# A change to a kernel

A Trainium2 kernel in raw Bass. Each change is traced through the code before it is run; then its result is given, and at the end why.

## The inputs

The reference program's inputs, by name, type and shape:

~~~text
x: float32 [4, 512, 512]
ctx_512: float32 [4, 512, 128]
L0_xattn_q_norm_w: float32 [512]
L0_xattn_k_norm_w: float32 [128]
L0_xattn_w_out: float32 [512, 512]
L0_ffn_W_router: float32 [512, 8]
L0_ffn_W_gate: float32 [512, 1376]
L0_ffn_W_up: float32 [512, 1376]
L0_ffn_W_down: float32 [1376, 512]
L0_ffn_sA_gate: float32 [512, 8]
L0_ffn_sB_gate: float32 [8, 1376]
L0_ffn_sA_up: float32 [512, 8]
L0_ffn_sB_up: float32 [8, 1376]
L0_ffn_sA_down: float32 [1376, 8]
L0_ffn_sB_down: float32 [8, 512]
L0_ffn_A_gate: float32 [8, 512, 8]
L0_ffn_B_gate: float32 [8, 8, 1376]
L0_ffn_A_up: float32 [8, 512, 8]
L0_ffn_B_up: float32 [8, 8, 1376]
L0_ffn_A_down: float32 [8, 1376, 8]
L0_ffn_B_down: float32 [8, 8, 512]
L0_ffn_expert_bias: float32 [8]
L1_xattn_W_k: float32 [128, 128]
L1_xattn_b_k: float32 [128]
L1_xattn_ln_gamma: float32 [512]
L1_xattn_ln_beta: float32 [512]
L1_ffn_router_w: float32 [64, 512]
L1_ffn_w_gate: float32 [64, 512, 192]
L1_ffn_w_up: float32 [64, 512, 192]
L1_ffn_w_down: float32 [64, 192, 512]
~~~

## The kernel

This version passes the check below. Parts that the changes do not touch are left out, as marked.

~~~python
import concourse.bass as bass
from concourse import mybir
F32 = mybir.dt.float32
F32R = mybir.dt.float32r
BF16 = mybir.dt.bfloat16
U32 = mybir.dt.uint32
ALU = mybir.AluOpType
ACT = mybir.ActivationFunctionType
AX = mybir.AxisListType.X
P = 128
B, T, C = 4, 512, 512
NT = T // P
KC = C // P
H, G = 16, 4
HPG = H // G
HD = C // H
CKV = G * HD
# ... lines 18 to 32 left out
E1, K1, F1, CAP = 64, 8, 192, 128
FR, CH = F1 - P, C // 2
EDOWN, EREST = KC * 2 * F1, KC * 2 * F1 + C
ECOLS = EREST + CH
NTOK = B * T
SB, GE = 8, 8
SA = CAP // SB
# ... lines 40 to 42 left out
FAR = 1024.0
# ... lines 44 to 47 left out
HROW = C + E1
ABSENT = -3.0e38
EPS_LN, EPS_RMS, EPS_SIM = 1e-5, 1e-5, 1e-6
class Chain:
    def __init__(self, engine, sem, per, base=0):
        self.engine, self.sem, self.per, self.base, self.n = engine, sem, per, base, 0
# ... lines 54 to 57 left out
    def post(self, instruction):
        self.n += 1
        instruction.then_inc(self.sem, 1)
        return self.n
    def need(self, n):
        self.engine.wait_ge(self.sem, self.base + n)
    def end(self):
        assert self.n == self.per, (self.sem, self.n, self.per)
def build(nc, x, ctx_in, w, out, hx, acc):
# ... lines 67 to 78 left out
    PS = nc.alloc_psum_tensor("PS", [P, 8 * 512], F32)
    def bank(i, a=0, b=512, parts=P):
        return PS[0:parts, i * 512 + a:i * 512 + b]
    projected = PS[:, 2 * 512:4 * 512].rearrange("p (t c) -> p t c", t=NT)[:, :, 0:PJ]
    ident = sb("ident", [P, P])
# ... lines 84 to 87 left out
    IDX = sb("IDX", [P, E1], U32)
    before = sb("before", [P, P], BF16)
    ones = sb("ones", [P, P], BF16)
    steps_of = sb("steps_of", [P, SA + SB])
    numbers = sb("numbers", [P, 3])
    same = sb("same", [P, GE])
    SLOTS = sb("SLOTS", [P, C])
    TAKEN = sb("TAKEN", [P, E1])
    AT = sb("AT", [P, NT, E1])
    MK = sb("MK", [P, NT, E1], BF16)
# ... lines 98 to 124 left out
    rw = sb("rw", [P, KC, E1])
    low_rows = sb("low_rows", [P, 1])
    X = sb("X", [P, NT, C])
# ... lines 128 to 132 left out
    KV = sb("KV", [P, NT, CKV])
    ST6 = sb("ST6", [P, NT, 6])
    MV = sb("MV", [P, NT, 2])
    sm = [sb(f"sm{i}", [P, NT]) for i in range(6)]
    COV = sb("COV", [P, P])
    one = sb("one", [P, 1])
    key_sum, key_shift = sb("key_sum", [P, 1]), sb("key_shift", [P, 1])
    XN = sb("XN", [P, NT, C])
# ... lines 141 to 148 left out
    XW, QA, QB = XN[:, 0, :], XN[:, 1, :], XN[:, 2, :]
# ... lines 150 to 157 left out
    SSUM = sb("SSUM", [P, NT * HPG])
# ... lines 159 to 166 left out
    XTF = sb("XTF", [P, KC, T])
    Y = XN
# ... lines 169 to 201 left out
    HN = sb("HN", [P, NT, HROW])
    SCR = sb("SCR", [P, 2 * NT * E1])
    SC, SR = (SCR[:, i * NT * E1:(i + 1) * NT * E1].rearrange("p (t e) -> p t e", t=NT) for i in range(2))
    OT1 = SCR
    t8 = sb("t8", [P, NT, 8])
    nmx = sb("nmx", [P, NT])
# ... lines 208 to 213 stand in the diff
    assert place["at"] <= low_base + 2048
    place["at"] = lg_base
    LOW01 = sb("LOW01", [P, E1, SB], BF16)
# ... lines 217 to 219 left out
    SPREAD = sb("SPREAD", [P, SB, P])
# ... lines 221 to 238 left out
    HIGH4 = [sb(f"HIGH4_{t}", [P, E1, SA], BF16) for t in range(NT)]
    LOW4 = [[sb(f"LOW4_{i}_{t}", [P, E1, SB], BF16) for t in range(NT)] for i in range(3)]
    OWN = sb("OWN", [P, SB, E1])
# ... lines 242 to 256 left out
    def row(g):
        return slice(g, g + 1) if isinstance(g, int) else bass.ds(g, 1)
    def rows(ap, n):
# ... lines 260 to 266 stand in the diff
             "xn_ready xT_ps xT_hi xT_lo pj_ps sig_ready lg_ready lx_ps lx_hi lx_lo wxT_ps wxT_sb "
             "wg_hi wg_lo wd_hi wd_lo gate_ps up_ps sil_ready hid_ready hh_ready hl_ready dn_ps ha_ps "
             "ld_ready ld_hi ld_lo ffn_ps x2_ready "
# ... lines 270 to 276 stand in the diff
    scattered = [sem("scattered_even"), sem("scattered_odd")]
    acc_zeroed, combined = sem("acc_zeroed"), sem("combined")
    lists_loaded, spread_loaded, idx_ready = sem("lists_loaded"), sem("spread_loaded"), sem("idx_ready")
    expert_loaded = [sem(f"expert_loaded{s}") for s in range(NW)]
    gathered = [sem(f"gathered{s}") for s in range(NX)]
    LISTS = [(before, w["before"]), (ones, w["ones"]), (steps_of, w["steps_of"]), (numbers, w["numbers"]),
             (same, w["same"])]
    tables_loaded, setup_loaded, setup_dve, setup_act, setup_pool = (sem(n) for n in (
# ... lines 285 to 287 left out
    CONSTANTS = [(wk, w["wk"]), (low_rows, w["low_rows"]),
                 (rw, w["rw"]), (wo_raw, w["wo"]), (ac_raw, w["acat"]), (bd_raw, w["bdown"])]
    SETUP_LOADED = 16 * (len(CONSTANTS) + 4)
# ... lines 291 to 296 left out
    def alone(engine, name):
        engine.sem_inc(S["alone_" + name], 1)
# ... lines 299 to 352 left out
        def bank(self, *unit):
            return self.banks[self.at[unit] % len(self.banks)]
# ... lines 355 to 389 left out
    with nc.Block() as block:
        @block.sync
        def _(sp):
# ... lines 393 to 420 left out
            def feed(b):
                last = b == B - 1
# ... lines 423 to 438 left out
                for f in range(2, NF):
# ... lines 440 to 444 left out
                    if last and f == NF - 1:
                        sp.wait_ge(S["tile_ps"], 1 + NT * (B - 1))
                        sp.dma_start(SPREAD[:, :, :], w["spread"]).then_inc(spread_loaded, 16)
                if last:
                    sp.wait_ge(S["ffn_ps"], 1 + NT * B)
# ... lines 450 to 452 left out
                sp.wait_ge(S["x3_ready"], 1 + NT * (b + 1))
                alone(sp, "sp")
                sp.dma_start(rows(out[span(b, T), :], NT), X[:, :, :]).then_inc(S["out_stored"], 16)
            def store_rows(b):
                sp.wait_ge(S["gates_ready"], 1 + b + 1)
                alone(sp, "sp")
                sp.dma_start(rows(hx[span(b, T), :], NT), HN[:, :, :]).then_inc(S["hx_stored"], 16)
            for b in range(B - 1):
# ... lines 461 to 467 stand in the diff
            alone(sp, "sp")
            sp.dma_start(rows(gate_cols, NT), HN[:, :, C:HROW]).then_inc(S["hx_stored"], 16)
            def reload(e, s, r):
                sp.wait_ge(M["y_ps"], 1 + e + 1 - NW)
                alone(sp, "sp")
                sp.wait_ge(expert_loaded[s], 16 * r)
                alone(sp, "sp")
# ... lines 475 to 477 left out
        def _(pool):
# ... lines 479 to 483 left out
            def front_power(fb, n):
                pool.wait_ge(S["f_in"], 1 + 2 * fb + n)
                part = slice(NT, 2 * NT) if n == 1 else slice(0, NT)
                ins = pool.tensor_tensor(finv[:, part], fvar[:, part], mhalf[:, part], ALU.pow)
                ins.then_inc(S["f_out"], 1)
            def front_q(fb, t, qab=(QA, QB)):
# ... lines 490 to 492 left out
                pool.tensor_tensor(QR[:, row(t), :], qab[0].unsqueeze(1), qab[1].unsqueeze(1), ALU.add).then_inc(S["q_ready"], 1)
# ... lines 494 to 537 left out
            def ffn(b):
                last = b == B - 1
# ... lines 540 to 555 left out
                pool.tensor_tensor(KVT[:, :], KVT[:, :], gam[:, :], ALU.mult).then_inc(S["gam_ready"], 1)
# ... lines 557 to 652 left out
        def _(act):
# ... lines 654 to 689 left out
            def attention(a, turns, b):
                tail = b is not None
                def turned(g, t, n0, nh=1):
                    turns.turn(act, "P", g, t, n0, nh)
                    src = bank(turns.bank("P", g, t, n0, nh), 0, nh * (t + 1) * P)
                    src = src.rearrange("p (n j q) -> p n j q", n=nh, q=P) if nh > 1 else src.rearrange(
                        "p (j q) -> p j q", q=P)
                    act.activation(prob_T(t, n0, nh), src, ACT.Copy).then_inc(S["ring_a"], 1)
# ... lines 698 to 704 left out
                def exp_y(t):
                    act.wait_ge(S["y_ready"], 1 + NT * b + t + 1)
                    act.activation(Y[:, t, :], Y[:, t, :], ACT.Exp, bias=nmx[:, t:t + 1],
                                   accum_out=ssum[:, t:t + 1]).then_inc(S["e_ready"], 1)
# ... lines 709 to 717 left out
                for g in range(G):
# ... lines 719 to 756 left out
                    if tail and g == 0:
                        turns.turn(act, "o1")
                        act.activation(OT1[:, :], bank(turns.bank("o1")), ACT.Copy,
                                       scale=float(C) ** -0.5).then_inc(S["ring_a"], 1)
# ... lines 761 to 770 left out
            def softmax_exp(b):
                act.wait_ge(S["lgt_max"], 1 + b + 1)
                act.activation(SC[:, :, :], SC[:, :, :], ACT.Exp).then_inc(S["lgt_exp"], 1)
            def keys_values(a):
# ... lines 775 to 777 left out
                act.activation(KVT[:, :], bank(0), ACT.Identity, bias=bk_col[:, 0:1],
                               accum_out=key_sum[:, :]).then_inc(S["kv_act"], 1)
# ... lines 780 to 786 left out
            def ffn(b):
# ... lines 788 to 793 left out
                def normed(t):
                    act.activation(XN[:, t, :], X[:, t, :], ACT.Identity, bias=sm[4][:, t:t + 1],
                                   scale=sm[1][:, t:t + 1]).then_inc(S["xn_ready"], 1)
                def turned(t):
                    act.wait_ge(S["xT_ps"], 1 + NT * b + t + 1)
                    act.activation(XTH[:, :, t * P:(t + 1) * P], bank(TURNED_BANK[t]).rearrange(
                        "p (k q) -> p k q", k=KC), ACT.Copy).then_inc(S["xT_hi"], 1)
                for half, (t0, t1) in enumerate(((0, 1), (2, 3))):
# ... lines 802 to 804 left out
                    if half == 1:
                        act.wait_ge(S["cov_ps"], 1 + b + 1)
                        act.activation(COV[:, :], bank(0, 0, P), ACT.Copy, scale=1.0 / T).then_inc(S["cov_sb"], 1)
# ... lines 808 to 812 left out
                act.activation(r8[0][:, :, :], projected[:, :, 0:E0], ACT.Exp, scale=-1.0).then_inc(S["sig_ready"], 1)
                def wd_hi(slot):
                    act.activation(WHI[slot][:, WD:WSPLIT], WRAW[slot][:, WD:WSPLIT], ACT.Copy).then_inc(S["wd_hi"], 1)
# ... lines 816 to 831 left out
                for h in range(2):
                    act.wait_ge(S["lx_ps"], 1 + 2 * b + h + 1)
                    act.activation(LX1[0:RE, h, :], bank(6 + h, parts=RE), ACT.Copy).then_inc(S["lx_hi"], 1)
                    act.activation(LX2[:, h, :], bank(6 + h, parts=LRS), ACT.Copy).then_inc(S["lx_hi"], 1)
                act.wait_ge(S["wxT_ps"], 1 + b + 1)
                act.activation(WXT[:, :], bank(3, parts=LR), ACT.Copy).then_inc(S["wxT_sb"], 1)
# ... lines 838 to 844 left out
                act.activation(LDH[:, :], LD[:, :], ACT.Copy).then_inc(S["ld_hi"], 1)
            def last_tail(b):
                for t in range(NT):
# ... lines 848 to 863 stand in the diff
            keys_values(0)
            for b in range(B - 1):
                ffn(b)
                first_group(b + 1)
                attention(b + 1, ring(b + 1), b)
# ... lines 869 to 881 stand in the diff
                act.activation(XGT[u][:, :, :], bank(u).rearrange("p (k q) -> p k q", k=KC),
                               ACT.Copy).then_inc(M["xgt_sb"], 1)
            def expert_silu(e, u):
# ... lines 885 to 887 left out
            def expert_out(e, s):
# ... lines 889 to 891 left out
                act.activation(YE[s % NY][:, :].rearrange("p (h c) -> p h c", h=2),
                               PS[:, 5 * 512:7 * 512].rearrange("p (h c) -> p h c", h=2)[:, :, 0:CH], ACT.Copy).then_inc(M["y_sb"], 1)
# ... lines 894 to 906 left out
        def _(dve):
# ... lines 908 to 910 left out
            def sig(instruction, name, value):
                instruction.then_inc(S[name], 1)
                dve.wait_ge(S[name], 1 + value)
            def front_norms(fb):
                fstep.base, fstep.n = front_base(fb) if fb else 0, 0
                dve.wait_ge(S["ctx_loaded"], 16 * (fb + 1))
                alone(dve, "dve")
                for i in range(2 * NT):
                    if i == NT:
                        dve.wait_ge(S["x_loaded"], 16 * (fb + 1))
# ... lines 921 to 940 left out
                sig(dve.tensor_scalar(fvar[:, 0:NT], fsquare[:, :], EPS_RMS, None, ALU.add), "f_in", 2 * fb + 2)
# ... lines 942 to 945 left out
            def front_q(fb, t, qab=(QA, QB)):
                sc, mn = fscale[:, t:t + 1], FMV[:, NT + t, 0:1]
                def turned(dst, a0, a1, table, b0, b1):
                    return dve.scalar_tensor_tensor(out=heads(dst, b0, b1), in0=heads(XW, a0, a1), scalar=sc,
                                                    in1=table[:, t, b0:b1].unsqueeze(1).broadcast_to([P, H, b1 - b0]),
                                                    op0=ALU.mult, op1=ALU.mult)
# ... lines 952 to 956 left out
            def front_k(fb):
                groups = lambda ap, a, z: ap.rearrange("p (t g d) -> p t g d", t=NT, d=HD)[:, :, :, a:z]
                per_row = XW.rearrange("p (t c) -> p t c", t=NT)
                def turned(dst, a0, a1, table, b0, b1):
                    return dve.tensor_tensor(groups(dst, b0, b1), groups(XW, a0, a1),
                                             table[:, :, b0:b1].unsqueeze(2).broadcast_to([P, NT, G, b1 - b0]), ALU.mult)
# ... lines 963 to 981 left out
                def turned(dst, a0, a1, table, b0, b1):
                    return dve.tensor_tensor(parts(dst, b0, b1), parts(raw, a0, a1), per_tile(table, b0, b1, n), ALU.mult)
# ... lines 984 to 1034 left out
            def inverse_root(b, n):
                dve.wait_ge(S["norm_out"], 1 + NORMS * b + n)
# ... lines 1037 to 1043 left out
            def normed(b, n, dst, ready, t0=0, t1=NT):
                inverse_root(b, n)
                for t in range(t0, t1):
                    dve.tensor_scalar(dst[:, t, 0:C], X[:, t, :], MV[:, t, 0:1], sm[1][:, t:t + 1],
                                      ALU.subtract, ALU.mult).then_inc(S[ready], 1)
# ... lines 1049 to 1051 left out
                dve.tensor_tensor(X[:, t, :], bank(4 + t), X[:, t, :], ALU.add).then_inc(S["x2_ready"], 1)
            def stats_x2(b, t):
                dve.wait_ge(S["x2_ready"], 1 + NT * b + ranks_order(b).index(t) + 1)
                return step.post(dve.bn_stats(ST6[:, t, :], X[:, t, :]))
            def weighted(src, name, value):
                sig(dve.tensor_tensor(Y[:, NT - 1, :], src, OT1[:, :], ALU.mult), name, value)
            def similarity_variances(b, src, done):
                inverse_root(b, 3)
                done(dve.tensor_tensor(sm[3][:, :], src, sm[5][:, :], ALU.mult))
                step(dve.tensor_tensor(sm[2][:, :], sm[3][:, :], sm[5][:, :], ALU.mult))
                sig(dve.tensor_scalar(sm[0][:, :], sm[2][:, :], 0.0, EPS_SIM, ALU.max, ALU.add), "norm_in", NORMS * b + 4)
# ... lines 1063 to 1065 left out
            def similar(t, src):
                return dve.scalar_tensor_tensor(out=Y[:, t, :], in0=src, scalar=sm[4][:, t:t + 1], in1=bet[:, :],
                                                op0=ALU.mult, op1=ALU.add)
            def peak_y(t):
                dve.tensor_reduce(nmx[:, t:t + 1], Y[:, t, :], AX, ALU.max, negate=True).then_inc(S["y_ready"], 1)
            def divide_y(b, t0, t1):
                dve.wait_ge(S["e_ready"], 1 + NT * b + t1)
                step(dve.reciprocal(sm[2][:, t0:t1], ssum[:, t0:t1]))
            def x3(t):
                dve.scalar_tensor_tensor(out=X[:, t, :], in0=Y[:, t, :], scalar=sm[2][:, t:t + 1],
                                         in1=X[:, t, :], op0=ALU.mult, op1=ALU.add).then_inc(S["x3_ready"], 1)
            def stats_x3(b, t):
                dve.wait_ge(S["x3_ready"], 1 + NT * b + t + 1)
                return step.post(dve.bn_stats(ST6[:, t, :], X[:, t, :]))
            def attention(a, turns, b):
# ... lines 1081 to 1093 left out
                def turned(g, t, n0, nh=1):
                    turns.turn(dve, "P", g, t, n0, nh)
                    src = bank(turns.bank("P", g, t, n0, nh), 0, nh * (t + 1) * P)
                    src = src.rearrange("p (n j q) -> p n j q", n=nh, q=P) if t == 1 else src.rearrange(
                        "p (j q) -> p j q", q=P)
                    dve.tensor_copy(prob_T(t, n0, nh), src).then_inc(S["ring_d"], 1)
# ... lines 1100 to 1123 left out
                def y(t):
                    similar(t, of_ring("sim", t)).then_inc(S["ring_d"], 1)
                def peak(t):
                    turns.out(dve, "sim", t)
                    peak_y(t)
# ... lines 1129 to 1139 left out
                for g in range(G):
# ... lines 1141 to 1201 left out
                    if norm:
                        dve.wait_ge(S["hx_stored"], 16 * (b + 1))
# ... lines 1204 to 1213 left out
                    if sims:
                        y(2)
                        peak(2)
                    if soft:
                        divide_y(b, 2, 4)
                        x3(2)
# ... lines 1220 to 1225 stand in the diff
            def gates_begin(b, logits):
                step(dve.tensor_reduce(sm[2][:, :], logits, AX, ALU.max))
                sig(dve.tensor_tensor(SC[:, :, :], logits, sm[2][:, :].unsqueeze(2).broadcast_to([P, NT, E1]),
                                      ALU.subtract), "lgt_max", b + 1)
            def gates_rest(b):
                dve.wait_ge(S["lgt_exp"], 1 + b + 1)
                step(dve.tensor_reduce(sm[2][:, :], SC[:, :, :], AX, ALU.add))
# ... lines 1233 to 1243 left out
                sig(dve.tensor_scalar(MK[:, :, :], SR[:, :, :], 0.0, None, ALU.is_lt), "mk_ready", b + 1)
# ... lines 1245 to 1255 left out
            def positions(b, bk):
# ... lines 1257 to 1266 left out
            def high(t, dst):
                return dve.tensor_tensor(dst[:, :, :], AT[:, t, :].bitcast(U32).unsqueeze(2).broadcast_to([P, E1, SA]),
                                         steps_of[:, 0:SA].unsqueeze(1).broadcast_to([P, E1, SA]), ALU.is_equal)
            def low_01(t, dst):
                return dve.tensor_tensor(dst[:, :, :], SC[:, t, :].bitcast(U32).unsqueeze(2).broadcast_to([P, E1, SB]),
                                            steps_of[:, SA:SA + SB].unsqueeze(1).broadcast_to([P, E1, SB]), ALU.is_equal)
# ... lines 1273 to 1280 left out
            def list_step(b, f):
                if f == LIST_PAIRS[0] - 1:
                    dve.wait_ge(lists_loaded, 16 * len(LISTS))
                    positions(b, 3)
                if f - 2 in LIST_PAIRS:
                    fold(b, LIST_PAIRS.index(f - 2))
                if f + 1 in LIST_PAIRS:
                    q = LIST_PAIRS.index(f + 1)
                    for t in (2 * q, 2 * q + 1):
                        high(t, HIGH[t % 2]).then_inc(S["high_ready"], 1)
# ... lines 1291 to 1302 stand in the diff
                                      same[:, :].unsqueeze(1).unsqueeze(3).broadcast_to([P, E1 // GE, GE, SB]),
                                      ALU.mult), "own_ready", 1)
                dve.wait_ge(S["list_ps"], 1 + 1)
                step(dve.tensor_scalar(TAKEN[:, :], bank(5, 0, E1), 0.0, numbers[:, 0:1], ALU.is_equal, ALU.mult))
                dve.scalar_tensor_tensor(out=IDX[:, :], in0=bank(5, 0, E1), scalar=-1.0, in1=TAKEN[:, :], op0=ALU.add,
                                         op1=ALU.add).then_inc(idx_ready, 1)
            def shifts(a, n, t0, t1):
                inverse_root(a, n)
                sig(dve.scalar_tensor_tensor(out=sm[4][:, t0:t1], in0=MV[:, t0:t1, 0], scalar=-1.0, in1=sm[1][:, t0:t1],
                                             op0=ALU.mult, op1=ALU.mult), "shift_ready", 2 * a + n)
            def after_attention(a):
                def x1(t):
                    dve.wait_ge(S["op_ps"], 1 + NT * a + t + 1)
                    dve.tensor_tensor(X[:, t, :], bank(2 + t), XIN[:, t, :], ALU.add).then_inc(S["x1_ready"], 1)
# ... lines 1317 to 1319 left out
                dve.wait_ge(S["out_stored"], 16 * (a + 1))
# ... lines 1321 to 1333 left out
            def ffn(b):
                last = b == B - 1
# ... lines 1336 to 1442 left out
                sig(dve.tensor_tensor(LD[:, :], bank(2, parts=LR), WXT[:, :], ALU.mult), "ld_ready", b + 1)
                dve.wait_ge(S["ld_hi"], 1 + b + 1)
                sig(dve.tensor_tensor(LDL[:, :], LD[:, :], LDH[:, :], ALU.subtract), "ld_lo", b + 1)
# ... lines 1446 to 1485 stand in the diff
            for b in range(B - 1):
                ffn(b)
                attention(b + 1, ring(b + 1), b)
                after_attention(b + 1)
            ffn(B - 1)
            last_tail(B - 1)
# ... lines 1492 to 1517 left out
        def _(pe):
# ... lines 1519 to 1537 left out
            def ranks_out(b, t):
                sl = slice(t * P, (t + 1) * P)
                three(bank(4 + t), (LDH[:, sl], LDL[:, sl]), (bdH[:, :], bdL[:, :]), False, True,
                      skip_group_check=True).then_inc(S["ffn_ps"], 1)
            def keep_clock(bk, n):
                for _ in range(n):
                    pe.matmul(bank(bk).rearrange("p (r k) -> p r k", k=P), identb[:, :],
                              mask_qk[:, :].unsqueeze(1).broadcast_to([P, NT, P]), start=True, stop=True)
# ... lines 1546 to 1574 left out
            def attention(a, turns, b):
# ... lines 1576 to 1582 left out
                def turn(g, t, n0, nh=1):
                    first = {3: 0, 2: 4, 1: 8, 0: 12}[t]
# ... lines 1585 to 1617 left out
                def normed_T(t):
# ... lines 1619 to 1626 left out
                    mm.then_inc(S["xT4_ps"], 1)
# ... lines 1628 to 1634 left out
                def similarity(t):
                    pe.wait_ge(S["gam_ready"], 1 + b + 1)
                    turns.free(pe, "sim", t)
                    pe.matmul(bank(turns.bank("sim", t)), OT1[:, t * P:(t + 1) * P], KVT[:, :], start=True,
                              stop=True).then_inc(S["ring_ps"], 1)
                def spread():
                    turns.out(pe, "o1")
                    pe.wait_ge(S["cov_sb"], 1 + b + 1)
# ... lines 1643 to 1653 left out
                def row_T(t):
                    pe.wait_ge(S["x2_ready"], 1 + NT * b + RANKS.index(t) + 1)
                    turns.free(pe, "xT3", t)
                    bk = turns.bank("xT3", t)
                    for k in range(KC):
                        mm = pe.transpose(bank(bk, k * P, (k + 1) * P), X[:, t, k * P:(k + 1) * P], ident[:, :])
                    mm.then_inc(S["ring_ps"], 1)
                def logits():
                    pe.wait_ge(S["xT4_sb"], 1 + NT * (b + 1))
                    for t in range(NT):
                        for k in range(KC):
# ... lines 1665 to 1670 stand in the diff
                    mm.then_inc(S["ctxT_ps"], 1)
                for g in range(G):
                    scores_next(g, 2)
                    if tail and g == 0:
                        pe.wait_ge(S["x2_ready"], 1 + NT * b + 3)
# ... lines 1676 to 1718 left out
                        scores_next(g + 1, 1)
                    if tail and g == 1:
                        similarity(2)
                    if tail and g == 0:
# ... lines 1723 to 1728 stand in the diff
                def projected_out(t, k0, k1):
                    sl = slice(t * P, (t + 1) * P)
                    for k in range(k0, k1):
                        mm = three(bank(2 + t), (OTH[:, k, sl], OTL[:, k, sl]), (woH[:, k, :], woL[:, k, :]),
# ... lines 1733 to 1735 left out
                if a == 0:
                    pe.wait_ge(setup_pool, 3)
                    pe.wait_ge(setup_loaded, SETUP_LOADED)
# ... lines 1739 to 1758 left out
            def positions(b, bk):
                pe.wait_ge(S["mk_ready"], 1 + b + 1)
# ... lines 1761 to 1769 left out
            def one_hots(bk, high, low, first, last):
                for e in range(0, E1, GE):
                    mm = pe.matmul(bank(bk, e * SB, (e + GE) * SB), high[:, e:e + GE, :].rearrange("p e a -> p (e a)"),
                                   low[:, e:e + GE, :].rearrange("p e c -> p (e c)"),
                                   start=(first and e == 0), stop=last,
                                   skip_group_check=True)
                return mm
            def list_step(b, f):
# ... lines 1778 to 1781 left out
                if f in LIST_PAIRS:
# ... lines 1783 to 1787 left out
                    for t in (2 * q, 2 * q + 1):
                        pe.wait_ge(S["high_ready"], 1 + NT * b + t + 1)
                        pe.wait_ge(S["low_ready"], 1 + NT * b + t + 1)
# ... lines 1791 to 1797 stand in the diff
                keep_clock(0, 18)
                for t in range(NT):
                    pe.wait_ge(S["high_ready"], 1 + NT * b + t + 1)
                    for i in range(2):
                        pe.wait_ge(S["low_ready"], 1 + NT * b + 2 * t + i + 1)
                        mm = one_hots(7, HIGH4[t], LOW4[1 + i][t], False, i == 1 and t == NT - 1)
                    mm.then_inc(S["tile_ps"], 1)
                pe.wait_ge(spread_loaded, 16)
                pe.wait_ge(S["own_ready"], 1 + 1)
                for c in range(SB):
                    mm = pe.matmul(bank(5, 0, E1), SPREAD[:, c, :], OWN[:, c, :], start=(c == 0), stop=(c == SB - 1))
                mm.then_inc(S["list_ps"], 1)
                keep_clock(3, 22)
            def ffn(b):
                def turned(t):
                    pe.wait_ge(S["xn_ready"], 1 + NT * b + t + 1)
                    for k in range(KC):
                        mm = pe.transpose(bank(TURNED_BANK[t], k * P, (k + 1) * P), XN[:, t, k * P:(k + 1) * P],
                                          ident[:, :])
                    mm.then_inc(S["xT_ps"], 1)
# ... lines 1818 to 1830 left out
                mm.then_inc(S["cov_ps"], 1)
# ... lines 1832 to 1861 left out
                def down_first():
# ... lines 1863 to 1868 left out
                    def ranks_down(h, *w):
                        for part in w:
                            pe.matmul(bank(2, parts=LR), part[:, WAD:WAD + LR], h[:, :], start=False, stop=False,
                                      skip_group_check=True)
# ... lines 1873 to 1933 left out
                three(bank(2, parts=LR), (hi[:, WAD:WAD + LR], lo[:, WAD:WAD + LR]), (HH[slot][:, :], HL[slot][:, :]),
                      False, True, skip_group_check=True).then_inc(S["ha_ps"], 1)
                for t in range(NT):
                    sl = slice(t * P, (t + 1) * P)
                    mm = three(bank(4 + t), (HH[slot][:, sl], HL[slot][:, sl]),
                               (hi[:, WD:WD + C], lo[:, WD:WD + C]), False, False, skip_group_check=True)
                mm.then_inc(S["dn_ps"], 1)
            def last_tail(b):
                pe.wait_ge(S["ld_lo"], 1 + b + 1)
# ... lines 1943 to 1983 stand in the diff
            first_group(0)
            attention(0, ring(0), None)
            for b in range(B - 1):
# ... lines 1987 to 2014 left out
            def expert_out(e, s, r):
# ... lines 2016 to 2020 left out
                for h in range(2):
                    half = slice(h * FR, (h + 1) * FR)
# ... lines 2023 to 2028 left out
            def expert(e, s, r):
                last = isinstance(e, int) and e == E1 - 1
# ... lines 2031 to 2040 left out
def shape_constants():
# ... lines 2042 to 2062 left out
    scale = float(HD) ** -0.5
# ... lines 2064 to 2122 left out
~~~

## The check

Each version is built for the chip and then run in the instruction-level simulator with its race detector on. The run must end, and the outputs must be finite and agree with the reference within bounds. A version can fail by a data race, a semaphore race, a deadlock, NaN or inf, wrong values, a read of memory that it has not written, or a refusal by the build. The simulator fills memory that was never written with NaN and refuses most reads of bytes that still belong to an earlier tile.

## Change 1, to the kernel above

~~~diff
--- before.py
+++ after.py
@@ -208,6 +208,8 @@
     ssum = sb("ssum", [P, NT])
     low_base = place["at"]
     RDB = sb("RDB", [P, NT * HPG, HD])
+    UR = RDB[:, 0:2 * NT, :].rearrange("p (t a) d -> p t (a d)", t=NT)
+    TOP_E = RDB[:, 2 * NT:2 * NT + 1, :].rearrange("p a (t e) -> p t (a e)", t=NT)
     IDX1 = [sb(f"IDX1_{s}", [P, 1], U32) for s in range(NX)]
     place["at"] = low_base
     LOW = [sb(f"LOW{i}", [P, E1, SB], BF16) for i in range(2)]
@@ -260,7 +262,7 @@
         return ap.rearrange("(t p) c -> p t c", p=P)
     def bcast(ap, n):
         return ap.rearrange("(a n) -> a n", a=1).broadcast_to([P, n])
-    names = ("x_loaded ctx_loaded f_in f_out f_dve alone_dve alone_pool alone_pe alone_sp "
+    names = ("x_loaded ctx_loaded f_in f_out f_dve alone_dve alone_pool alone_sp "
              "qab_ready q_ready k_ready norm_in norm_out ctxT_ps ctxT_sb kvT_ps kv_ps kv_act kv_row "
              "stack_ready stack_T stack_sb_a s_ps s_max p_ready ring_ps ring_a ring_d pv_ps out_sb sums_inv o_ready "
              "oT_hi oT_lo oT_last_hi oT_last_lo op_ps x1_ready "
@@ -270,7 +272,7 @@
              "qv_ready xT3_ps xT3_sb o1_ps o1_sb sim_ps y_ready e_ready x3_ready "
              "xn4_ready xT4_ps xT4_sb lgt_ps lgt_max lgt_exp mk_ready pos_ps pos_taken high_ready low_ready tile_ps "
              "pair_out low_01 own_ready list_ps "
-             "shift_ready cov_ps cov_sb gam_ready gates_ready hx_stored out_stored dve_step  g_dve g_pool").split()
+             "rw_sum shift_ready cov_ps cov_sb gam_ready gates_ready hx_stored out_stored dve_step  g_dve g_pool").split()
     S = {n: sem(n) for n in names}
     w_loaded = [sem("w_loaded0"), sem("w_loaded1")]
     M = {n: sem("m_" + n) for n in ("idx xgt_ps xgt_sb gu_ps sil wc hm_twice hm hmt_ps hmt_sb y_ps y_sb added".split())}
@@ -461,7 +463,7 @@
                 feed(b)
             feed(B - 1)
             hidden_rows, gate_cols = hx[NTOK - T:NTOK, 0:C], hx[NTOK - T:NTOK, C:HROW]
-            sp.wait_ge(S["xn4_ready"], 1 + NT * B)
+            sp.wait_ge(S["xn_ready"], 1 + NT * (B + 1))
             alone(sp, "sp")
             sp.dma_start(rows(hidden_rows, NT), HN[:, :, 0:C]).then_inc(S["hx_stored"], 16)
             sp.wait_ge(S["gates_ready"], 1 + B)
@@ -848,16 +850,48 @@
                     act.wait_ge(S["xT3_ps"], 1 + t + 1)
                     act.activation(XTF[:, :, t * P:(t + 1) * P], bank(t).rearrange("p (k q) -> p k q", k=KC),
                                    ACT.Copy).then_inc(S["xT3_sb"], 1)
-                act.wait_ge(S["o1_ps"], 1 + 1)
-                act.activation(OT1[:, :], bank(4), ACT.Copy, scale=float(C) ** -0.5).then_inc(S["o1_sb"], 1)
-                for t in range(NT):
+                for half in range(2):
+                    act.wait_ge(S["o1_ps"], 1 + half + 1)
+                    act.activation(OT1[:, half * 2 * P:(half + 1) * 2 * P], bank(4 + half, 0, 2 * P), ACT.Copy,
+                                   scale=float(C) ** -0.5).then_inc(S["o1_sb"], 1)
+                def exp_y(t):
                     act.wait_ge(S["y_ready"], 1 + NT * b + t + 1)
                     act.activation(Y[:, t, :], Y[:, t, :], ACT.Exp, bias=nmx[:, t:t + 1],
                                    accum_out=ssum[:, t:t + 1]).then_inc(S["e_ready"], 1)
+                def turned(t):
+                    act.wait_ge(S["xT4_ps"], 1 + NT * b + t + 1)
+                    act.activation(XTF[:, :, t * P:(t + 1) * P], bank(t).rearrange("p (k q) -> p k q", k=KC),
+                                   ACT.Copy).then_inc(S["xT4_sb"], 1)
+                exp_y(0)
+                exp_y(1)
+                turned(0)
+                exp_y(2)
+                turned(1)
+                exp_y(3)
+                turned(2)
+                turned(3)
+            def last_rows(b):
+                def low_tile(t):
+                    act.wait_ge(S["low_01"], 1 + t + 1)
+                    act.activation(LOW4[1][t][:, :, :], LOW4[0][t][:, :, :], ACT.Copy,
+                                   scale=numbers[:, 1:2]).then_inc(S["low_ready"], 1)
+                    act.activation(LOW4[2][t][:, :, :], LOW4[0][t][:, :, :], ACT.Copy,
+                                   scale=float(NTOK - T + t * P)).then_inc(S["low_ready"], 1)
+                act.wait_ge(S["hx_stored"], 16 * (b + 1))
+                act.wait_ge(S["shift_ready"], 1 + 2 * B + 2)
                 for t in range(NT):
-                    act.wait_ge(S["xT4_ps"], 1 + NT * b + t + 1)
-                    act.activation(XTF[:, :, t * P:(t + 1) * P], bank(4 + t).rearrange("p (k q) -> p k q", k=KC),
-                                   ACT.Copy).then_inc(S["xT4_sb"], 1)
+                    act.activation(HN[:, t, 0:C], X[:, t, :], ACT.Identity, bias=sm[4][:, t:t + 1],
+                                   scale=sm[1][:, t:t + 1]).then_inc(S["xn_ready"], 1)
+                low_tile(0)
+                for t in range(NT):
+                    act.activation(UR[:, t, :], bank(4, t * E1, (t + 1) * E1), ACT.Exp, bias=nmx[:, t:t + 1],
+                                   scale=sm[1][:, t:t + 1], accum_out=ssum[:, t:t + 1]).then_inc(S["lgt_exp"], 1)
+                low_tile(1)
+                for t in range(NT):
+                    act.activation(TOP_E[:, t, :], t8[:, t, :], ACT.Exp, bias=nmx[:, t:t + 1],
+                                   scale=sm[1][:, t:t + 1]).then_inc(S["lgt_exp"], 1)
+                low_tile(2)
+                low_tile(3)
             first_stacks()
             first_group(0)
             attention(0, ring(0), None)
@@ -869,13 +903,7 @@
                 keys_values(b + 1)
             ffn(B - 1)
             last_tail(B - 1)
-            softmax_exp(B - 1)
-            for t in range(NT):
-                act.wait_ge(S["low_01"], 1 + t + 1)
-                act.activation(LOW4[1][t][:, :, :], LOW4[0][t][:, :, :], ACT.Copy,
-                               scale=numbers[:, 1:2]).then_inc(S["low_ready"], 1)
-                act.activation(LOW4[2][t][:, :, :], LOW4[0][t][:, :, :], ACT.Copy,
-                               scale=float(NTOK - T + t * P)).then_inc(S["low_ready"], 1)
+            last_rows(B - 1)
             def gathered_T(e, u):
                 act.wait_ge(M["xgt_ps"], 1 + e + 1)
                 act.wait_ge(M["gu_ps"], 1 + e - 1 if not isinstance(e, int) or e > 1 else 1)
@@ -1220,6 +1248,10 @@
                         x3(3)
                         n = stats_x3(b, 0)
                 normalise(G - 1)
+                if not tail:
+                    dve.wait_ge(S["rw_sum"], 1 + 1)
+                    step(dve.scalar_tensor_tensor(out=rw[:, :, :], in0=bank(1, 0, E1).unsqueeze(1).broadcast_to([P, KC, E1]),
+                                                  scalar=-1.0 / C, in1=rw[:, :, :], op0=ALU.mult, op1=ALU.add))
                 dve.wait_ge(S["oT_last_hi"], 1 + a + 1)
                 sig(dve.tensor_tensor(OTL[:, G - 1, :], OT[:, (G - 1) % 2, :], OTH[:, G - 1, :], ALU.subtract),
                     "oT_last_lo", a + 1)
@@ -1291,12 +1323,7 @@
                         step(low_01(t, LOW01))
                         sig(dve.tensor_scalar(LOW[t % 2][:, :, :], LOW01[:, :, :], numbers[:, 1 + t % 2:2 + t % 2], None,
                                               ALU.mult), "low_ready", NT * b + t + 1)
-            def last_list():
-                b = B - 1
-                positions(b, 6)
-                for t in range(NT):
-                    low_01(t, LOW4[0][t]).then_inc(S["low_01"], 1)
-                    high(t, HIGH4[t]).then_inc(S["high_ready"], 1)
+            def last_slots():
                 dve.wait_ge(S["tile_ps"], 1 + NT * B)
                 parts = bank(7).rearrange("p (g e c) -> p g e c", g=E1 // GE, c=SB)
                 sig(dve.tensor_tensor(OWN[:, :, :].rearrange("p c (g e) -> p g e c", e=GE), parts,
@@ -1446,40 +1473,84 @@
             def last_tail(b):
                 for t in range(NT):
                     x2(b, t)
-                    if t > 0:
-                        stats_x2(b, t - 1)
-                step.need(stats_x2(b, NT - 1))
+                for t in range(NT):
+                    n = stats_x2(b, t)
+                step.need(n)
                 aggregate()
                 variances(b, 3, EPS_LN)
                 dve.wait_ge(S["sim_ps"], 1 + 1)
-                weighted(bank(5), "qv_ready", 1)
-                dve.wait_ge(S["sim_ps"], 1 + 4)
-                similarity_variances(b, bank(6, 0, NT), step)
+                weighted(bank(6), "qv_ready", 1)
+                dve.wait_ge(S["sim_ps"], 1 + 3)
+                similarity_variances(b, bank(7, 0, NT), step)
                 similarity_scales(b)
-                made = [0] * NT
-                for t in range(NT + 1):
-                    if t < NT:
-                        dve.wait_ge(S["sim_ps"], 1 + (2, 3, 5, 6)[t])
-                        made[t] = step.post(similar(t, bank(t)))
-                    if t > 0:
-                        step.need(made[t - 1])
-                        peak_y(t - 1)
-                divide_y(b, 0, NT - 1)
-                for t in range(NT - 1):
-                    x3(t)
-                    n = stats_x3(b, t)
-                divide_y(b, NT - 1, NT)
-                x3(NT - 1)
-                n = stats_x3(b, NT - 1)
-                step.need(n)
+                def y(t):
+                    dve.wait_ge(S["sim_ps"], 1 + (2, 4, 5, 6)[t])
+                    return step.post(similar(t, bank(t)))
+                def peak(t, made):
+                    step.need(made)
+                    peak_y(t)
+                def router_row(t):
+                    return bank(4, t * E1, (t + 1) * E1)
+                def top(t):
+                    dve.wait_ge(S["lgt_ps"], 1 + b + t + 1)
+                    alone(dve, "dve")
+                    return step.post(dve.max(t8[:, t, :], router_row(t)))
+                def chosen(t, n):
+                    step.need(n)
+                    alone(dve, "dve")
+                    return step.post(dve.match_replace(SR[:, t, :], t8[:, t, :], router_row(t), ABSENT))
+                first = y(0)
+                second = y(1)
+                peak(0, first)
+                third = y(2)
+                peak(1, second)
+                divide_y(b, 0, 1)
+                x3(0)
+                fourth = y(3)
+                peak(2, third)
+                divide_y(b, 1, 2)
+                x3(1)
+                peak(3, fourth)
+                divide_y(b, 2, 3)
+                x3(2)
+                stats_x3(b, 0)
+                divide_y(b, 3, 4)
+                x3(3)
+                stats_x3(b, 1)
+                n = top(0)
+                stats_x3(b, 2)
+                chosen(0, n)
+                n = top(1)
+                last = stats_x3(b, 3)
+                chosen(1, n)
+                step.need(last)
                 aggregate()
                 variances(b, 5, EPS_LN)
+                chosen(2, top(2))
+                step.need(chosen(3, top(3)))
+                sig(dve.tensor_scalar(MK[:, :, :], SR[:, :, :], 0.5 * ABSENT, None, ALU.is_lt), "mk_ready", b + 1)
+                inverse_root(b, 5)
+                dve.scalar_tensor_tensor(out=sm[4][:, :], in0=MV[:, :, 0], scalar=-1.0, in1=sm[1][:, :], op0=ALU.mult,
+                                         op1=ALU.mult).then_inc(S["shift_ready"], 1)
+                dve.scalar_tensor_tensor(out=nmx[:, :], in0=t8[:, :, 0], scalar=-1.0, in1=sm[1][:, :], op0=ALU.mult,
+                                         op1=ALU.mult).then_inc(S["shift_ready"], 1)
+                step(dve.tensor_scalar(AT[:, :, :], SR[:, :, :], 0.5 * ABSENT, FAR, ALU.is_ge, ALU.mult))
+                step(dve.tensor_tensor(AT[:, :, :], AT[:, :, :], TAKEN[:, :].unsqueeze(1).broadcast_to([P, NT, E1]),
+                                       ALU.add))
+                positions(b, 6)
+                for t in range(NT):
+                    low_01(t, LOW4[0][t]).then_inc(S["low_01"], 1)
+                    high(t, HIGH4[t]).then_inc(S["high_ready"], 1)
+                dve.wait_ge(S["lgt_exp"], 1 + b + 2 * NT)
+                step(dve.tensor_reduce(sm[2][:, :], TOP_E, AX, ALU.add))
+                step(dve.scalar_tensor_tensor(out=sm[3][:, :], in0=ssum[:, :], scalar=1e-20, in1=sm[2][:, :], op0=ALU.mult,
+                                              op1=ALU.add))
+                step(dve.reciprocal(sm[2][:, :], sm[3][:, :]))
+                step(dve.tensor_tensor(UR, UR, MK[:, :, :], ALU.mult))
                 dve.wait_ge(S["hx_stored"], 16 * (b + 1))
-                normed(b, 5, HN, "xn4_ready")
-                dve.wait_ge(S["lgt_ps"], 1 + b + 1)
-                gates_begin(b, bank(4, 0, NT * E1).rearrange("p (t e) -> p t e", t=NT))
-                gates_rest(b)
-                last_list()
+                sig(dve.tensor_tensor(HN[:, :, C:HROW], UR, sm[2][:, :].unsqueeze(2).broadcast_to([P, NT, E1]), ALU.mult),
+                    "gates_ready", b + 1)
+                last_slots()
             attention(0, ring(0), None)
             assert fstep.n == KSTEPS["f_dve"] + KSTEPS["f_more"], fstep.n
             after_attention(0)
@@ -1665,6 +1736,13 @@
                             mm = pe.matmul(bank(1, t * E1, (t + 1) * E1), XTF[:, k, t * P:(t + 1) * P], rw[:, k, :],
                                            start=(k == 0), stop=(k == KC - 1))
                     mm.then_inc(S["lgt_ps"], 1)
+                def router_sums():
+                    pe.wait_ge(setup_loaded, SETUP_LOADED)
+                    pe.wait_ge(setup_dve, 4)
+                    for k in range(KC):
+                        mm = pe.matmul(bank(1, 0, E1), one[:, :].broadcast_to([P, P]), rw[:, k, :], start=(k == 0),
+                                       stop=(k == KC - 1))
+                    mm.then_inc(S["rw_sum"], 1)
                 def context_T():
                     for t in range(NT):
                         mm = pe.transpose(bank(0, t * P, (t + 1) * P), CTX[:, t, :], ident[:, :])
@@ -1723,6 +1801,8 @@
                         pe.wait_ge(S["x2_ready"], 1 + NT * (b + 1))
                     if g == G - 1:
                         context_T()
+                        if not tail:
+                            router_sums()
                     times_v(g)
                     if tail and g == 0:
                         keys_out()
@@ -1791,7 +1871,6 @@
                         one_hots(3, HIGH[t % 2], LOW[t % 2], t % 2 == 0, t % 2 == 1).then_inc(S["tile_ps"], 1)
             def last_list():
                 b = B - 1
-                keep_clock(0, 16)
                 pe.wait_ge(S["pair_out"], 1 + 2 * b)
                 pe.matmul(bank(7), ident[:, :], SLOTS[:, :], start=True, stop=False, skip_group_check=True)
                 positions(b, 6)
@@ -1943,41 +2022,47 @@
                 for t in range(NT):
                     ranks_out(b, t)
                 pe.wait_ge(S["pair_out"], 1 + 2 * b)
-                for t in range(NT):
-                    pe.wait_ge(S["x2_ready"], 1 + NT * b + t + 1)
+                def row_T(t, ready, name):
+                    pe.wait_ge(S[ready], 1 + NT * b + t + 1)
                     for k in range(KC):
                         mm = pe.transpose(bank(t, k * P, (k + 1) * P), X[:, t, k * P:(k + 1) * P], ident[:, :])
-                    mm.then_inc(S["xT3_ps"], 1)
-                pe.wait_ge(S["xT3_sb"], 1 + NT)
-                for k in range(KC):
-                    mm = pe.matmul(bank(4), KV[:, k, :], XTF[:, k, :], start=(k == 0), stop=(k == KC - 1))
-                mm.then_inc(S["o1_ps"], 1)
+                    mm.then_inc(S[name], 1)
+                for t in range(NT):
+                    row_T(t, "x2_ready", "xT3_ps")
+                for half in range(2):
+                    pe.wait_ge(S["xT3_sb"], 1 + 2 * half + 2)
+                    for k in range(KC):
+                        mm = pe.matmul(bank(4 + half, 0, 2 * P), KV[:, k, :], XTF[:, k, half * 2 * P:(half + 1) * 2 * P],
+                                       start=(k == 0), stop=(k == KC - 1))
+                    mm.then_inc(S["o1_ps"], 1)
                 pe.wait_ge(S["gam_ready"], 1 + B)
-                pe.wait_ge(S["o1_sb"], 1 + 1)
-                pe.matmul(bank(5), COV[:, :], OT1[:, :], start=True, stop=True).then_inc(S["sim_ps"], 1)
+                pe.wait_ge(S["o1_sb"], 1 + 2)
+                pe.matmul(bank(6), COV[:, :], OT1[:, :], start=True, stop=True).then_inc(S["sim_ps"], 1)
                 def similarity(t):
                     pe.matmul(bank(t), OT1[:, t * P:(t + 1) * P], KVT[:, :], start=True,
                               stop=True).then_inc(S["sim_ps"], 1)
-                similarity(0)
-                similarity(1)
-                pe.wait_ge(S["qv_ready"], 1 + 1)
-                for t in range(NT):
-                    mm = pe.matmul(bank(6, t, t + 1), Y[:, NT - 1, t * P:(t + 1) * P], one[:, :], start=True, stop=True)
-                mm.then_inc(S["sim_ps"], 1)
-                similarity(2)
-                similarity(3)
-                keep_clock(7, 54)
-                for t in range(NT):
-                    pe.wait_ge(S["xn4_ready"], 1 + NT * b + t + 1)
-                    for k in range(KC):
-                        mm = pe.transpose(bank(4 + t, k * P, (k + 1) * P), HN[:, t, k * P:(k + 1) * P], ident[:, :])
-                    mm.then_inc(S["xT4_ps"], 1)
-                for t in range(NT):
+                def logits(t):
                     pe.wait_ge(S["xT4_sb"], 1 + NT * b + t + 1)
                     for k in range(KC):
                         mm = pe.matmul(bank(4, t * E1, (t + 1) * E1), XTF[:, k, t * P:(t + 1) * P], rw[:, k, :],
                                        start=(k == 0), stop=(k == KC - 1))
-                mm.then_inc(S["lgt_ps"], 1)
+                    mm.then_inc(S["lgt_ps"], 1)
+                similarity(0)
+                pe.wait_ge(S["qv_ready"], 1 + 1)
+                for t in range(NT):
+                    mm = pe.matmul(bank(7, t, t + 1), Y[:, NT - 1, t * P:(t + 1) * P], one[:, :], start=True, stop=True)
+                mm.then_inc(S["sim_ps"], 1)
+                for t in range(1, NT):
+                    similarity(t)
+                keep_clock(6, 14)
+                row_T(0, "x3_ready", "xT4_ps")
+                logits(0)
+                row_T(1, "x3_ready", "xT4_ps")
+                logits(1)
+                row_T(2, "x3_ready", "xT4_ps")
+                logits(2)
+                row_T(3, "x3_ready", "xT4_ps")
+                logits(3)
                 last_list()
             pe.wait_ge(tables_loaded, TABLES_LOADED)
             keep_clock(7, 10)
~~~

### Trace

1. The hunks in order.
 - `UR` and `TOP_E` become views of `RDB`.
 - In the names, `alone_pe` goes and `rw_sum` comes.
 - SP's hidden-row store waits on `xn_ready` instead of `xn4_ready`.
 - ACT's tail splits OT1 over banks 4 and 5, interleaves `exp_y` with `turned`, and gains `last_rows` (HN, UR, TOP_E, LOW4).
 - DVE centres `rw` from bank 1 in `attention(0)`, turns `last_list` into `last_slots`, and gets a new `last_tail` with `top`, `chosen`, MK, AT and gates.
 - PE gains `router_sums`, loses a `keep_clock`, and its tail uses banks 0 to 3, 4, 5, 6 and 7 with `logits(t)` posting per tile.

2. Views. `RDB` is [128, 16, 32]. `UR` takes rows 0 to 7: t=4, a=2, d=32 gives [128, 4, 64]. `TOP_E` takes row 8: 32 values as [128, 4, 8]. They are disjoint. `LOW` shares these 2048 bytes. Could PE still read LOW when ACT writes UR? ACT first waits for `shift_ready` from DVE, whose x2 work follows PE's last `ranks_out`, issued after the earlier lists; matmuls complete in program order by the Trainium skill's TensorE page. UR and TOP_E are written under their own view before DVE reduces them, so no read is early.

3. Counts with B=4, NT=4. `xn_ready`: 16 from four `ffn` calls plus 4 from `last_rows`, so 1+20 is met by the last HN write. `shift_ready`: `shifts` uses values 2a+n, giving 1+8 before the tail; two posts reach `1 + 2 * B + 2` = 11. `lgt_exp`: three earlier softmaxes, then 4+4 posts, and DVE waits for 1+3+8. `lgt_ps`: three before, then `1 + b + t + 1` = 5, 6, 7, 8. All agree. `sim_ps`: COV matmul 1, similarity(0) 2, variance 3, then 4, 5, 6; DVE's `(2, 4, 5, 6)[t]` matches.

4. `hx_stored` at 16*(b+1) = 64: ACT and DVE both wait for it. Could the hidden store's increments meet it? SP issues that store only after `xn_ready` 21, and ACT posts those after passing 64 itself. The value is already 64, so DVE's wait cannot be met by a partial later DMA. HN columns 0:C (ACT) and C:HROW (DVE) are disjoint.

5. `rw` centring. PE waits for `setup_loaded`, sums four k-slices into bank 1, and posts `rw_sum`; DVE waits, then subtracts sum/C in place. The normalised rows have zero mean, so shifting a column of `rw` leaves the earlier batches' logits alone, while the last batch can use raw X: x·rw_c times `sm[1]` is the logit. `row_T` and Exp with `scale=sm[1]` and `bias=nmx` fit this. Whether bank 1 is free at g = G-1, and whether `setup_dve` 4 covers `one`, lie in left-out lines.

6. Banks 0 to 3 in the tail. `row_T(t, "x2_ready", ...)` writes bank t, ACT copies it, and PE waits for `xT3_sb` 1+4 before similarity. DVE's y(t) reads bank t; the second `row_T(t)` waits for `x3_ready` t+1, which follows y(t). XTF slices are rewritten only after both `o1_ps` posts. Bank 6: `weighted(bank(6))` posts `qv_ready`, which PE awaits before `keep_clock(6, 14)`. Bank 7: its variance columns are consumed before any `x3_ready`, so before `last_list` writes it. Each reuse is ordered.

7. OT1 and SCR overlap: `chosen` writes SR = SCR[:, 256:512], read as OT1 by similarity(2) and (3). DVE passed `sim_ps` 6 in y(3) first. `weighted` on DVE completed through `sig`. Y[:, 3] is rewritten by y(3) after the variance matmuls (3 < 6). No overlap remains.

8. Bank 4, the logits. PE writes `bank(4, t * E1, (t + 1) * E1)` for t=0, posts `lgt_ps`, then goes on: `row_T(1, ...)`, `logits(1)`, `row_T(2, ...)`, `logits(2)`, `row_T(3, ...)`, `logits(3)`, all into bank 4. DVE does `dve.wait_ge(S["lgt_ps"], 1 + b + t + 1)` and then `dve.max(t8[:, t, :], router_row(t))`, a read of the same bank. For top(0) the wait is 5, met after `logits(0)` alone. Does anything hold PE's later writes until the read is done?

9. Follow PE's waits. `logits(2)` waits for `xT4_sb` 1+12+3, posted by ACT's `turned(2)`. That waits for `xT4_ps` from `row_T(2)`, which waits for `x3_ready` of tile 2. `turned(2)` sits on ACT after `exp_y(3)`, which needs `y_ready` 4 from `peak(3)`. On DVE, `peak(3)` and `x3(2)` both precede `top(0)`. `logits(3)` needs `x3(3)`, also before `top(0)`. So neither later write depends on a DVE instruction at or after `top(0)`.

10. The other direction: `top(0)` requires e_ready 4 and `lgt_ps` 5. e_ready 4 means `turned(1)` has been issued before on ACT, but not that `logits(2)` or `logits(3)` has finished. `exp_y(3)` releases DVE (divide, x3(3), stats) and ACT's `turned(2)` together, so matmuls into bank 4 fall near DVE's reads. `chosen(0)` and `top(1)` read bank 4 equally without waiting for `lgt_ps` 8.

11. Do disjoint columns save it? Columns 0:64 against 128:192 share no byte. The Trainium skill's PSUM page says a TensorE write and a VectorE read in one bank and 32-partition quadrant at once collide even at disjoint columns, and asks for guarding by bank. All 128 partitions are touched by both. The `start=True` of a later tile clears only written-bits, not earlier data, so the values themselves would survive; the fault is the conflict. The old tail posted `lgt_ps` once after all four tiles, and that wait is what has gone.

12. Remaining places. ACT reads bank 4 for UR after `shift_ready` 11, behind `top(3)` and the last `chosen`, so that reader is ordered. ACT's `low_tile` calls depend on DVE posts that come before DVE's `lgt_exp` wait, so there is no cycle. `dve.max` has one PSUM input, allowed on VectorE. The gate formula, UR*MK over the top-8 sum, is finite.

13. Weighing: counts, aliases and values close. The open fault is bank 4, where PE's `logits(2)` and `logits(3)` and DVE's `top(0)`, `chosen(0)` and `top(1)` have no order in either direction. The expected first failure is a PSUM bank conflict; a pass would need a detector that looks only at bytes.

Verdict before the run: it fails with a data race (chance of passing: 30 in 100).

### Result

The version failed with a data race.

~~~text
PsumBankConflict: PSUM bank conflict (core 0): DVE READ(PS) and the earlier PE WRITE(PS) both use PSUM bank 4, partitions 0-31, and nothing orders them: the earlier instruction is PE instruction #4618 and engine DVE is only synchronized with PE instructions through #4614.
Prior Instruction I-12601 :  PE Matmult out=[dt.float32@PS_set+2112:[[4096, 128], [1, 64]]] in=[dt.float32@rw_87_set+192:[[256, 128], [1, 64]], dt.float32@XTF_135_set+1664:[[2048, 128], [1, 128]]] start_tensor_calc=False stop_tensor_calc=True tile_size=(128, 128) tile_position=(0, 0)  update:S[lgt_ps]++1
Current Instruction I-6475 : DVE Max out=[dt.float32@t8_162_set:[[32, 128], [1, 8]]] in=[dt.float32@PS_set+2048:[[4096, 128], [1, 64]]]  update:S[dve_step]++1
~~~

## Trying a fix

Steps 8 and 11 found this. Offset 2112 with `rw` offset 192 is the prior PE matmul, `logits(1)`, k=3; offset 2048 is the current DVE `top(0)`, both in bank 4. Separate tile banks retain per-tile overlap; bank t is free after `xT4_sb`, once `keep_clock(0, 18)` moves.

~~~diff
--- before.py
+++ after.py
@@ -885,5 +885,5 @@
                 low_tile(0)
                 for t in range(NT):
-                    act.activation(UR[:, t, :], bank(4, t * E1, (t + 1) * E1), ACT.Exp, bias=nmx[:, t:t + 1],
+                    act.activation(UR[:, t, :], bank(t, 0, E1), ACT.Exp, bias=nmx[:, t:t + 1],
                                    scale=sm[1][:, t:t + 1], accum_out=ssum[:, t:t + 1]).then_inc(S["lgt_exp"], 1)
                 low_tile(1)
@@ -1491,5 +1491,5 @@
                     peak_y(t)
                 def router_row(t):
-                    return bank(4, t * E1, (t + 1) * E1)
+                    return bank(t, 0, E1)
                 def top(t):
                     dve.wait_ge(S["lgt_ps"], 1 + b + t + 1)
@@ -1875,5 +1875,5 @@
                 pe.matmul(bank(7), ident[:, :], SLOTS[:, :], start=True, stop=False, skip_group_check=True)
                 positions(b, 6)
-                keep_clock(0, 18)
+                keep_clock(4, 18)
                 for t in range(NT):
                     pe.wait_ge(S["high_ready"], 1 + NT * b + t + 1)
@@ -2045,5 +2045,5 @@
                     pe.wait_ge(S["xT4_sb"], 1 + NT * b + t + 1)
                     for k in range(KC):
-                        mm = pe.matmul(bank(4, t * E1, (t + 1) * E1), XTF[:, k, t * P:(t + 1) * P], rw[:, k, :],
+                        mm = pe.matmul(bank(t, 0, E1), XTF[:, k, t * P:(t + 1) * P], rw[:, k, :],
                                        start=(k == 0), stop=(k == KC - 1))
                     mm.then_inc(S["lgt_ps"], 1)
~~~

After `xT4_sb`, ACT has finished with bank t, and later tiles leave it alone while DVE reads. ACT reads all four banks before `lgt_exp` lets DVE reach `own_ready`, which precedes `keep_clock(3, 22)`. Bank 4 was released by `o1_sb`, so the moved `keep_clock` is safe. No count or space total changes. The main risk is a second fault in the new tail or in left-out lines that the early stop hid. Chance of passing: 80 in 100.

The patched version passed the check.

The pass confirms that separate banks for the four tiles remove the conflict and that no second fault stood behind it in the check; the version was not run on a chip. The patch cures the fault without adding a wait, and it keeps the per-tile `lgt_ps` posts. It gives up no overlap. No run tested the move to `keep_clock(4, 18)` alone, so its need rests on the code: ACT may still read `bank(0, 0, E1)` then.

## Why change 1 failed

The rule comes from the message, and the Trainium skill's PSUM page agrees: two engines on one bank and quadrant need an order, even on disjoint columns. Before the change one `lgt_ps` post after all four tiles gave DVE that order.

#4614 is likely the last transpose of `row_T(1)`, which DVE knows through ACT's `turned(1)` and `exp_y(3)`.

A run on a chip would be harmed whenever the accesses overlap: the PSUM page reports PSUM_COLLISION and mostly wrong read data.

The trace in hindsight. The forecast before the failing run was right. Steps 8, 10 and 11 decided it.

One phrase of step 8 is false: its "all into bank 4" takes in the `row_T` calls, but `row_T(t)` writes bank t, as step 6 says; only the `logits` calls write bank 4. Step 13 is incomplete: it names "`logits(2)` and `logits(3)`", while the reported writer is `logits(1)`, which `top(0)` at value 5 does not cover either. Step 10 fits the message: `turned(1)` reaches DVE's past, `logits(1)` does not.

Recounted and sound: `xn_ready` 21, `shift_ready` 11, `lgt_exp` 12, `lgt_ps` 5 to 8.

Step 5 left bank 1 and `setup_dve` to left-out lines; the patched version's pass settles them for the simulator. Step 4's 64 rests on a starting value in left-out lines. The trace named no second fault, and the pass showed none.

To carry over. When one post after several tiles becomes a post per tile, check whether the tiles share a PSUM bank and quadrant: unless something else orders them, an early reader of one tile on another engine can then meet the matmul writing a later one, even at other columns.
